# A change to a kernel

A Trainium2 kernel in raw Bass. Each change is traced through the code before it is run; then its result is given, and at the end why.

## The inputs

The reference program's inputs, by name, type and shape:

~~~text
L0_attn_Z_in: float32 [4, 256, 256]
L0_attn_A_l: float32 [32, 32]
L0_attn_r_l: float32 [1]
L0_attn_B_l: float32 [32, 32]
L0_attn_C_l: float32 [32, 32]
L0_ffn_rn_pre1: float32 [256]
L0_ffn_rn_pre2: float32 [256]
L0_ffn_rn_post1: float32 [256]
L0_ffn_rn_post2: float32 [256]
L0_ffn_rn_post: float32 [256]
L0_ffn_w_gate: float32 [256, 1024]
L0_ffn_w_up: float32 [256, 1024]
L0_ffn_w_down: float32 [1024, 256]
L0_ffn_router_w: float32 [256, 8]
L0_ffn_router_scale: float32 [256]
L0_ffn_per_expert_scale: float32 [8]
L0_ffn_we_gate: float32 [8, 256, 128]
L0_ffn_we_up: float32 [8, 256, 128]
L0_ffn_we_down: float32 [8, 128, 256]
L1_attn_w_dkv: float32 [128, 256]
L1_attn_w_q: float32 [256, 256]
L1_attn_w_uk: float32 [256, 128]
L1_attn_w_uv: float32 [256, 128]
L1_attn_w_o: float32 [256, 256]
L1_ffn_wg: float32 [256, 8]
L1_ffn_w1: float32 [8, 128, 256]
L1_ffn_w2: float32 [8, 256, 128]
~~~

## The kernel

This version passes the check below. Parts that the changes do not touch are left out, as marked.

~~~python
from collections import namedtuple
from contextlib import ExitStack
import concourse.bass as bass
from concourse import mybir
F32 = mybir.dt.float32
F32R = mybir.dt.float32r
U32 = mybir.dt.uint32
ALU = mybir.AluOpType
ACT = mybir.ActivationFunctionType
AX = mybir.AxisListType
P = 128
D = 256
# ... lines 13 to 15 left out
BLK = BT * P
KC = D // P
E = 8
J0 = 8
U0 = J0 + E
U1 = E
# ... lines 22 to 25 left out
HEADS = 16
HD = D // HEADS
SLOT = 32
SEQ = 256
LAG = 2
STAGES = ["ffn0", "attn0", "ffn0", "ffn1", "attn1", "ffn1"]
NORMS = [(0, 0), (0, 1), (1, 0), (2, 0), (1, 1), (2, 1), (3, 0), (3, 1), (4, 0), (4, 1), (5, 0), (5, 1)]
HOSTED = (1, 2)
BY_ACT = 7
WA = 2 * D + 2 * P + D + D + 2 * D
W_Q, W_C, W_K, W_V, W_O = 0, 2 * D, 3 * D, 4 * D, 5 * D
PAIRS = HEADS // 2
PAIR = 2 * HD
K_ROWS = 3 * PAIR
ONE_COL = K_ROWS + 4
GROUP = 4
TURN = 7
SUM = 14
OUT_STEPS = (28, 30, 33, 35, 37, 39)
V_STEPS = (25, 41)
# ... lines 46 to 59 stand in the diff
            return ctx.enter_context(nc.sbuf_tensor(name, shape, dt))
        def sem(name):
            return ctx.enter_context(nc.semaphore(name))
        ps = ctx.enter_context(nc.psum_tensor("ps", [P, 8, 512], F32))
        x = sb("x", [P, TILES, D])
        z2 = sb("z", [P, 2, BT, D])
        zh = sb("zh", [P, KC, BLK], F32R)
        zl = sb("zl", [P, KC, BLK], F32R)
        w1_h = sb("w1_h", [P, E, 2 * D], F32R)
        w1_l = sb("w1_l", [P, E, 2 * D], F32R)
        NST = 2
        stage = sb("stage", [P, NST, 3 * D])
        stage1 = stage
        wr_raw = sb("wr_raw", [P, 2, KC, E])
        wr_h = sb("wr_h", [P, 2, KC, P], F32R)
        wr_l = sb("wr_l", [P, 2, KC, P], F32R)
        pre_c = sb("pre_c", [P, 3, KC])
        post_b = sb("post_b", [P, 3 * D + E])
        ident = sb("ident", [P, P])
        cap_c = sb("cap_c", [P, 1])
        iota_b = sb("iota_b", [P, BT * E])
        gel = sb("gel", [P, 2, BLK])
        act32 = sb("act32", [P, 2, BLK])
        ah = sb("ah", [P, NA, BLK], F32R)
        al = sb("al", [P, NA, BLK], F32R)
# ... lines 85 to 98 left out
        small = sb("small", [SA, BLK])
# ... lines 100 to 115 left out
        a0 = sb("a0", [SA, 3 * SA])
        r0c = sb("r0c", [P, 1])
        m0 = sb("m0", [P, 2, P])
        pt = sb("pt", [SA, SA])
        mt = macc[:, :, :].rearrange("p (s c) d -> p s c d", c=2)
        att = comb[:, :, :].rearrange("p (s c) d -> p s c d", c=2)
        with ExitStack() as first:
            def sb0(name, shape, dt=F32R):
                return first.enter_context(nc.sbuf_tensor(name, shape, dt))
            w0u_h = sb0("w0u_h", [P, U0, KC, 2, P])
            w0u_l = sb0("w0u_l", [P, U0, KC, 2, P])
            w0d_h = sb0("w0d_h", [P, U0, D])
            w0d_l = sb0("w0d_l", [P, U0, D])
        wa_h = sb("wa_h", [P, WA], F32R)
        wa_l = sb("wa_l", [P, WA], F32R)
        bias = sb("bias", [P, 3 * P])
        ch = sb("ch", [P, BLK], F32R)
        cl = sb("cl", [P, BLK], F32R)
        qh = sb("qh", [P, 2, BLK], F32R)
        ql = sb("ql", [P, 2, BLK], F32R)
# ... lines 136 to 143 stand in the diff
        wa_raw = va[:, :, :, :].rearrange("p t h s -> p (t h s)")[:, 0:WA]
        rows_raw = pbt[:, :, :, :].rearrange("p g j q -> p (g j q)")[K_ROWS:P, 0:2 * SEQ]
        ot = [b[:, :, :].rearrange("p s (g q) -> p (s g) q", q=SEQ) for b in (gel, act32)]
# ... lines 147 to 152 stand in the diff
        x_in_s = [sem(f"x_loaded{b}") for b in range(3)]
        ident_s = sem("ident_loaded")
        pre_s = sem("pre_weights_loaded")
        const_s = sem("consts_loaded")
        stage_s = [sem(f"stage_loaded{i}") for i in range(NST)]
        out_s = sem("out_stored")
        x_half_s = sem("x_first_tiles_done")
        setup_pool = sem("setup_pool")
        wr_split = sem("router_split")
        w_hi = sem("weights_hi")
        w_lo = sem("weights_lo")
        bn_s = sem("ln_stats")
        mv_s = sem("ln_mean_var")
        zse_s = sem("ln_var_eps")
        zs_s = sem("ln_scale")
        mean_n_s = sem("ln_mean_negated")
        shift_z_s = sem("ln_shift")
        z_s = sem("z_ready")
        zt_s = sem("zt_ready")
        zh_s = sem("zh_ready")
# ... lines 173 to 193 left out
        rms_e_s = sem("rms_eps_added")
        rd_s = sem("dense_rms_ready")
        rm_s = sem("moe_rms_ready")
        rc_s = sem("sum_rms_ready")
        dn_s = sem("dense_normed")
        mn_s = sem("moe_normed")
        comb_s = sem("sum_ready")
        fin_s = sem("ffn_out_ready")
        x_s = [sem(f"x_done{b}") for b in range(2)]
        a0_set = sem("attn0_setup")
        pt_ps_s = sem("attn0_bc_in_psum")
        mt_ps_s = sem("attn0_mt_in_psum")
        px_ps_s = sem("attn0_px_in_psum")
        mt_s = sem("attn0_mt")
        px_s = sem("attn0_px")
        sc_ps_s = sem("attn0_scores_in_psum")
        att_s = sem("attn0_relu")
        attz_s = sem("attn0_corner")
        xz_s = sem("attn0_xz")
        o0_s = sem("attn0_out_in_psum")
# ... lines 214 to 225 stand in the diff
        wah_s = sem("attn1_weights_hi")
        wal_s = sem("attn1_weights_lo")
        q_ps = sem("q_in_psum")
        qh_s = sem("q_hi")
        ql_s = sem("q_lo")
        c_ps = sem("ckv_in_psum")
        ch_s = sem("ckv_hi")
        cl_s = sem("ckv_lo")
        k_ps = sem("k_in_psum")
        kh_s = sem("k_hi")
        kl_s = sem("k_lo")
        v_ps = sem("v_in_psum")
        v_s = sem("v_ready")
        s_ps = sem("scores_in_psum")
        sm_s = sem("scores_biased")
        shz_s = sem("shift_constants")
        shh_s = sem("shift_hi")
        shl_s = sem("shift_lo")
        sht_ps = sem("shift_t_in_psum")
        sht_s = sem("shift_t_ready")
        t_ps = sem("scores_t_in_psum")
# ... lines 247 to 259 left out
        plan, blocks = [], {"ffn0": 0, "ffn1": 0, "attn1": 0}
        chain = [(s, kind) for s, kind in enumerate(stages) if kind != "attn0"]
# ... lines 262 to 281 left out
        def units(st, b, kind):
            return {"ffn0": U0, "ffn1": U1}[kind] * ({"ffn0": st.d0, "ffn1": st.d1}[kind] + b * (st.kind == kind))
        def before(st, b):
            return st.kind if b else st.before
        attn1_p = [st.p for st in plan if st.kind == "attn1"][0]
        blocks_before_attn1 = [st.d1 for st in plan if st.kind == "attn1"][0] if "attn1" in stages else 0
        def prepare_at(st, b):
            return 5 if b == 0 else 4
        last_ffn0 = max(st.s for st in plan if st.kind == "ffn0")
# ... lines 291 to 302 left out
        def head(hd):
            return hd // 2 % SLOTS, hd % 2
        def pair_scores(gp):
            bank = ps[:, gp % 2, :]
            return bank[:, 0:SEQ], bank[:, SEQ:2 * SEQ], ps[:, MISC_BANK, 0:SEQ]
        def turned_bank(hd):
            return 3 + hd % 2
        def out_bank(n, t):
            return PV_BANK if t and n == 3 else OUT_BANK
        @block.sync
        def _(sp):
            def load_x(b):
                parts = 1 if b else 2
                for i in range(parts):
                    lo, hi = BT * b + BT * i // parts, BT * b + BT * (i + 1) // parts
                    sp.dma_start(x[:, lo:hi, :], x_in[P * lo:P * hi, :].rearrange("(t p) d -> p t d", p=P))\
                      .then_inc(x_in_s[2 * i + b], 16)
            def store(lo, hi):
                sp.dma_start(out[P * lo:P * hi, :].rearrange("(t p) d -> p t d", p=P), x[:, lo:hi, :]).then_inc(out_s, 16)
            def write(b, m, kind):
                hi, lo, hi_s, lo_s = ((qh, ql, qh_s, ql_s), (kh, kl, kh_s, kl_s))[kind]
                sp.wait_ge(hi_s, 2 * b + m + 1)
                sp.wait_ge(lo_s, 2 * b + m + 1)
                for i, src in enumerate((hi, lo)):
# ... lines 327 to 340 stand in the diff
                for part, hl in enumerate((0, 0, 1)):
# ... lines 342 to 348 stand in the diff
                    sp.wait_ge(w_lo, u - NST + 1)
                src, n = (w0[u], 3 * D) if u < U0 else (w1[u - U0], 2 * D)
                sp.dma_start(stage[:, u % NST, 0:n], src).then_inc(stage_s[u % NST], 16)
                if u == NST - 1:
                    load_x(1)
            if "attn1" in stages:
                for b in range(2):
                    sp.wait_ge(x_s[b], last_ffn0 + 1)
# ... lines 357 to 365 stand in the diff
                    read(h)
                for m, kind in ((0, 0), (0, 1), (1, 0), (1, 1)):
                    write(1, m, kind)
                for h in range(4, 8):
                    read(h)
            sp.wait_ge(x_s[0], len(stages))
            store(0, BT)
            sp.wait_ge(x_half_s, 1)
            store(BT, BT + 2)
            sp.wait_ge(x_s[1], len(stages))
            store(BT + 2, TILES)
            sp.wait_ge(out_s, 48)
        @block.gpsimd
        def _(pool):
            nc.gpsimd.memset(half[:, :], -0.5).then_inc(setup_pool, 1)
            nc.gpsimd.memset(wr_h[:, :, :, :].bitcast(F32), 0.0).then_inc(setup_pool, 1)
            nc.gpsimd.memset(wr_l[:, :, :, :].bitcast(F32), 0.0).then_inc(setup_pool, 1)
            pool.wait_ge(setup_pool, 1)
            state = {"rms": 0}
            def ln_scale(p):
                if p >= norms:
                    return
                kind = stages[NORMS[p][0]]
                if kind == "ffn0":
                    mul, add = 1.0 + RMS_EPS, RMS_EPS * LN_EPS
                else:
                    mul, add = 1.0, LN_EPS
                pool.wait_ge(mv_s, p + 1)
                if p:
                    pool.wait_ge(zs_s, p)
                nc.gpsimd.tensor_scalar(zs_e[:, :], mv[:, :, 1], mul, add, ALU.mult, ALU.add).then_inc(zse_s, 1)
                pool.wait_ge(zse_s, p + 1)
                if p:
                    pool.wait_ge(z_s, p)
                if p >= BY_ACT:
                    nc.gpsimd.tensor_scalar(mean_n[:, :], mv[:, :, 0], -1.0, None, ALU.mult).then_inc(mean_n_s, 1)
                nc.gpsimd.tensor_tensor(zs[:, :], zs_e[:, :], half[:, :], ALU.pow).then_inc(zs_s, 1)
                if p >= BY_ACT:
                    pool.wait_ge(mean_n_s, p - BY_ACT + 1)
                    pool.wait_ge(zs_s, p + 1)
                    nc.gpsimd.tensor_tensor(shift_z[:, :], mean_n[:, :], zs[:, :], ALU.mult).then_inc(shift_z_s, 1)
            def rms(i, squares, ready, fb, mul, add):
                pool.wait_ge(squares, fb + 1)
                nc.gpsimd.tensor_scalar(ssq_e[:, i, :], ssq[:, i, :], mul, add, ALU.mult, ALU.add).then_inc(rms_e_s, 1)
                state["rms"] += 1
                pool.wait_ge(rms_e_s, state["rms"])
                nc.gpsimd.tensor_tensor(rinv[:, i, :], ssq_e[:, i, :], half[:, :], ALU.pow).then_inc(ready, 1)
            def moe_rms(fb):
                rms(1, msq_s, rm_s, fb, 1.0 / D, RMS_EPS)
            def sum_rms(fb):
                rms(2, csq_s, rc_s, fb, 4.0 / D, 4.0 * RMS_EPS)
            def hidden_lo(st, b):
# ... lines 418 to 423 stand in the diff
                    nc.gpsimd.tensor_tensor(al[:, slot, :], act32[:, n % 2, :], ah[:, slot, :].bitcast(F32),
                                            ALU.subtract).then_inc(al1_s, 1)
                    if before(st, b) == "ffn0" and c == 1:
                        moe_rms(f0 - 1)
                    if before(st, b) == "ffn0" and c == 4:
                        sum_rms(f0 - 1)
                    if c == prepare_at(st, b):
                        ln_scale(norm(st, b) + 1)
                    if st.k + b == 1 and c >= U1 - WL and "attn1" in stages:
                        i = c - (U1 - WL)
                        cols = slice(i * WA // WL, (i + 1) * WA // WL)
                        if i == 0:
                            pool.wait_ge(wah_s, 1)
                        nc.gpsimd.tensor_tensor(wa_l[:, cols], wa_raw[:, cols], wa_h[:, cols].bitcast(F32),
                                                ALU.subtract).then_inc(wal_s, 1)
            def mask(hd):
                pool.wait_ge(exp_s, hd + 1)
# ... lines 441 to 453 stand in the diff
                    if st.kind == "ffn1":
                        hidden_lo(st, b)
                    elif st.kind == "ffn0":
                        fb = st.k + b
                        if fb:
                            moe_rms(fb - 1)
                            sum_rms(fb - 1)
                        ln_scale(fb * 2 if fb else 1)
                        rms(0, dsq_s, rd_s, fb, 1.0 / D, RMS_EPS)
                        if hosted(fb) is not None:
# ... lines 464 to 474 stand in the diff
                if st.kind == "ffn1" and st.k == 0 and "attn1" in stages:
                    pool.wait_ge(wal_s, WL)
                    nc.gpsimd.memset(va[:, :, :, :], 0.0).then_inc(wal_s, 1)
                    pool.wait_ge(wal_s, WL + 1)
                    nc.gpsimd.memset(va[:, :, :, HD:HD + 1], 1.0).then_inc(wal_s, 1)
                    nc.gpsimd.memset(shift[:, :, :, :], 0.0).then_inc(shz_s, 1)
                    pool.wait_ge(shz_s, 1)
                    nc.gpsimd.memset(shift[:, :, :, ONE_COL:ONE_COL + 1], 1.0).then_inc(shz_s, 1)
        @block.tensor
        def _(pe):
            def split3(o, lh, ll, rh, rl, start, stop, **kw):
                pe.matmul(o, lh, rh, start=start, stop=False, **kw)
                pe.matmul(o, ll, rh, start=False, stop=False, **kw)
                return pe.matmul(o, lh, rl, start=False, stop=stop, **kw)
            def transposes(p):
                pe.wait_ge(z_s, p + 1)
                if p == attn1_p + 1:
                    for done in (qh_s, ql_s):
                        pe.wait_ge(done, 2)
# ... lines 494 to 521 left out
            def block_start(st, b):
# ... lines 523 to 526 left out
                if before(st, b) != "attn1":
# ... lines 528 to 574 left out
            def down0(n):
# ... lines 576 to 580 left out
                if c == J0 and fb == 0 and "attn0" in stages:
                    pe.wait_ge(a0_set, 3)
                if c == J0:
                    pe.wait_ge(tk, TK * routed["ffn0", fb] + 1)
                    if hosted(fb) is not None:
                        pe.wait_ge(x_s[hosted(fb)], 2)
# ... lines 587 to 597 left out
            def ffn1(st):
                k = st.k
                for b in range(2):
                    for c in range(U1):
                        n, fb = U1 * (k + b) + c, k + b
                        last_out = before(st, b) == "attn1"
# ... lines 604 to 633 left out
            def down1(n):
                c, slot = n % U1, (U0 * f0 + n) % NA
# ... lines 636 to 638 left out
                if "attn1" in stages and n == U1 * 2:
                    pe.wait_ge(yt_s, 8)
                for t in range(BT):
                    mm = split3(ps[:, 6 - 2 * (n % 2) + t // 2, (t % 2) * D:(t % 2 + 1) * D],
                                ah[:, slot, t * P:(t + 1) * P], al[:, slot, t * P:(t + 1) * P],
                                w1_h[:, c, D:], w1_l[:, c, D:], True, True)
                mm.then_inc(down1_s, 1)
            def attn1(st):
# ... lines 647 to 654 left out
                pe.wait_ge(acc_s, E * f0 + U1 * st.d1 - 1)
# ... lines 656 to 665 left out
                for s in range(4 * HEADS + SUM):
                    if s < 4 * HEADS:
                        scores(s)
                    if TURN <= s < 4 * HEADS + TURN:
                        scores_t(s - TURN)
# ... lines 671 to 709 left out
                    pe.wait_ge(kl_s, 2)
                w = W_K + m * P
                split3(ps[:, k_bank(b, m), :], wa_h[:, w:w + P], wa_l[:, w:w + P], ch[:, :], cl[:, :], True, True)\
                    .then_inc(k_ps, 1)
            def project_v(n):
                if n == 1:
                    pe.wait_ge(qh_s, 1)
                    pe.wait_ge(ql_s, 1)
                elif n == 2:
                    pe.wait_ge(qh_s, 4)
                    pe.wait_ge(ql_s, 4)
                elif n == 3:
                    pe.wait_ge(yt_s, 2)
                for i in range(2):
                    t = 2 * (n % 2) + i
                    mm = split3(ps[:, v_bank(n), i * D:(i + 1) * D], ch[:, t * P:(t + 1) * P],
                                cl[:, t * P:(t + 1) * P], wa_h[:, W_V:W_V + D], wa_l[:, W_V:W_V + D], True, True)
                mm.then_inc(v_ps, 1)
            def scores(hd):
                gp, e = divmod(hd, 2)
# ... lines 730 to 737 stand in the diff
                    if gp >= 2:
                        pe.wait_ge(sm_s, 2 * gp - 3)
                    pe.matmul(both, qs[0:K_ROWS, slot, 0:P], k_both[:, :, 0:P], start=True, stop=True)
                elif gp:
                    pe.wait_ge(sm_s, 2 * gp)
                pe.matmul(second[e], qs[0:K_ROWS, slot, P:SEQ], k_both[:, e, :], start=True, stop=True).then_inc(s_ps, 1)
            def shift_turn(g):
                if g == 0:
                    pe.wait_ge(shz_s, 2)
                    pe.wait_ge(ch_s, 2)
                    pe.wait_ge(cl_s, 2)
                    pe.wait_ge(acc_s, E * f0 + U1 * blocks_before_attn1)
                pe.wait_ge(shl_s, g + 1)
                if g:
                    pe.wait_ge(sht_s, g)
                for i in range(4):
                    mm = pe.transpose(ps[:, 2, i * P:(i + 1) * P], shift[:, g % 2, i, :], ident[:, :])
                mm.then_inc(sht_ps, 1)
            def scores_t(hd):
# ... lines 757 to 763 stand in the diff
                    pe.wait_ge(kh_s, 4)
                    pe.wait_ge(kl_s, 4)
                pe.wait_ge(sht_s, hd // GROUP + 1)
                if hd >= 2:
                    pe.wait_ge(exp_s, hd - 1)
                pe.matmul(ps[:, bank, 0:P], ks[:, slot, e, P:SEQ], qs[:, slot, P:SEQ],
                          start=True, stop=True)
                pe.matmul(ps[:, bank, P:3 * P], ks[:, slot, e, 0:P], qs[:, slot, :],
                          start=True, stop=True).then_inc(t_ps, 1)
            def pv(g, c):
                n, gi = divmod(g, 4)
                if c == 0:
                    pe.wait_ge(cap_s, GROUP * (g + 1))
                    if gi == 0:
                        pe.wait_ge(v_s, n + 1)
                    if g:
                        pe.wait_ge(ot_s, g)
                for j in range(4):
                    o = ps[SLOT * j:SLOT * (j + 1), PV_BANK, g % 2 * SEQ + c * P:(g % 2 + 1) * SEQ]
                    mm = pe.matmul(o, va[:, 2 * (n % 2) + c, 4 * gi + j, :],
# ... lines 784 to 847 left out
            for st in plan:
                {"ffn0": ffn0, "ffn1": ffn1, "attn1": attn1}[st.kind](st)
# ... lines 850 to 852 left out
        def _(act):
            def weights_hi(u):
                act.wait_ge(stage_s[u % NST], 16 * (u // NST + 1))
                raw = stage[:, u % NST, :]
                if u < U0:
                    if u == 0:
                        act.wait_ge(pre_s, 16)
                    for kc in range(KC):
                        nc.scalar.activation(w0u_h[:, u, kc, :, :], raw[:, kc * D:(kc + 1) * D], ACT.Copy,
                                             scale=pre_c[:, int(u >= J0), kc:kc + 1])
                    nc.scalar.activation(w0d_h[:, u, :], raw[:, 2 * D:3 * D], ACT.Copy).then_inc(w_hi, 1)
                else:
                    nc.scalar.activation(w1_h[:, u - U0, :], raw[:, 0:2 * D], ACT.Copy).then_inc(w_hi, 1)
            def normalise(p):
# ... lines 867 to 869 left out
                for t in range(BT):
                    a = nc.scalar.activation(z2[:, b, t, :], x[:, BT * b + t, :], ACT.Identity, bias=shift_z[:, t:t + 1],
                                             scale=zs[:, t:t + 1])
                a.then_inc(z_s, 1)
            def z_hi(p):
                for kc in range(KC):
                    act.wait_ge(zt_s, KC * (zt_count(p) - 1) + kc + 1)
                    nc.scalar.activation(zh[:, kc, :], ps[:, kc, :], ACT.Copy).then_inc(zh_s, 1)
            def squares(i, src, wait, before, done):
# ... lines 879 to 881 left out
                for t in range(BT):
                    a = nc.scalar.activation(sq[:, t, :], src(t), ACT.Square, accum_out=ssq[:, i, t:t + 1])
                a.then_inc(done, 1)
            def logits_t_out(n, bank):
                act.wait_ge(lgt_ps_s, n + 1)
                nc.scalar.activation(lgt, ps[0:E, bank, :], ACT.Copy).then_inc(lgt_s, 1)
# ... lines 888 to 895 left out
            def act_hi(n):
# ... lines 897 to 899 left out
                nc.scalar.activation(ah[:, n % NA, :], act32[:, n % 2, :], ACT.Copy).then_inc(ah_s, 1)
# ... lines 901 to 907 left out
            def ffn0(st):
                p, k = st.p, st.k
                for b in range(2):
                    for c in range(U0):
# ... lines 912 to 927 left out
                        if fb == 3 and c < U1:
# ... lines 929 to 943 left out
            def ffn1(st):
                p, k = st.p, st.k
                for b in range(2):
                    for c in range(U1):
                        n, fb = U1 * (k + b) + c, k + b
                        if c == 0:
                            left_hi(st, b)
                            if before(st, b) != "attn1":
                                z_hi(p + b)
                            if before(st, b) == "attn1":
# ... lines 954 to 956 left out
                        act.wait_ge(h1_s, n + 1)
                        if n >= NA:
                            act.wait_ge(down1_s, n - NA + 1)
                        if n >= 2:
                            act.wait_ge(al1_s, n - 1)
                        elif n == 0 and f0:
                            act.wait_ge(al_s, U0 * f0)
                        if c == 0 and before(st, b) == "attn1":
                            act.wait_ge(ob_ps, 8)
                        nc.scalar.activation(act32[:, n % 2, :], ps[:, n % 3, :], ACT.Relu)
                        nc.scalar.activation(ah[:, (U0 * f0 + n) % NA, :], ps[:, n % 3, :], ACT.Relu).then_inc(ah1_s, 1)
                        if c == (1 if before(st, b) == "ffn0" else 2):
                            exps(routed["ffn1", fb])
                        if before(st, b) == "ffn0" and c == 1:
                            moe_squares(f0 - 1)
                        if before(st, b) == "ffn0" and c == 4:
                            sum_squares(f0 - 1)
                        if c == prepare_at(st, b) + 1 and p + b + 1 < norms:
                            normalise(p + b + 1)
# ... lines 976 to 987 stand in the diff
                    act.wait_ge(written_s[0][m], 32)
                nc.scalar.activation(qh[:, m, :], ps[:, q_bank(b, m), :], ACT.Copy, scale=-(HD ** -0.5)).then_inc(qh_s, 1)
            def c_hi(b):
                act.wait_ge(c_ps, b + 1)
                nc.scalar.activation(ch[:, :], ps[:, c_bank(b), :], ACT.Copy).then_inc(ch_s, 1)
            def k_hi(b, m):
                act.wait_ge(k_ps, 2 * b + m + 1)
                if b:
                    act.wait_ge(written_s[1][m], 32)
                nc.scalar.activation(kh[:, m, :], ps[:, k_bank(b, m), :], ACT.Copy).then_inc(kh_s, 1)
            def v_out(n):
                act.wait_ge(v_ps, n + 1)
                act.wait_ge(wal_s, WL + 2)
                if n >= 2:
                    act.wait_ge(pv_ps, 4 * (n - 1))
                t = 2 * (n % 2)
                nc.scalar.activation(va[:, t:t + 2, :, 0:HD], ps[:, v_bank(n), :].rearrange("p (t h d) -> p t h d", t=2, d=HD),
                                     ACT.Copy).then_inc(v_s, 1)
            def attn1(st):
                p = st.p
                z_hi(p)
                c_hi(0)
                q_hi(0, 0)
                q_hi(0, 1)
                k_hi(0, 0)
                k_hi(0, 1)
                normalise(p + 1)
                z_hi(p + 1)
                v_out(0)
                v_out(1)
# ... lines 1018 to 1029 stand in the diff
                            if s - HEADS * n == OUT_STEPS[3 * t + 1] + 1:
                                out_hi(n, t)
                    if s % GROUP == 1 and GROUP < s < 4 * HEADS + GROUP:
# ... lines 1033 to 1040 stand in the diff
                        out_t((s - SUM) // GROUP)
                    if s - 1 in V_STEPS:
                        v_out(2 + V_STEPS.index(s - 1))
                    if s == Z_STEP + 1 and st.after:
                        z_hi(p + 2)
# ... lines 1046 to 1059 stand in the diff
                if g >= SLOTS // 2:
                    act.wait_ge(t_ps, GROUP * (g - SLOTS // 2 + 1))
                nc.scalar.activation(qs[K_ROWS:P, slot:slot + 2, :],
                                     ps[K_ROWS:P, 2, :].rearrange("p (a q) -> p a q", a=2), ACT.Copy).then_inc(sht_s, 1)
            def probs(hd):
                act.wait_ge(t_ps, hd + 1)
                if hd >= 8:
                    act.wait_ge(pv_ps, hd // GROUP - 1)
                nc.scalar.activation(pbt[:, hd // GROUP % 2, hd % GROUP, :], ps[:, turned_bank(hd), 0:3 * P], ACT.Exp,
                                     scale=-1.0).then_inc(exp_s, 1)
            def out_t(g):
                act.wait_ge(pv_ps, g + 1)
                if g >= 8:
                    act.wait_ge(ob_ps, 2 * (g // 4 - 1))
                nc.scalar.activation(ot[g // 4 % 2][:, g % 4, :], ps[:, PV_BANK, g % 2 * SEQ:(g % 2 + 1) * SEQ], ACT.Copy).then_inc(ot_s, 1)
            def out_hi(n, t):
                act.wait_ge(o2_ps, 2 * n + t + 1)
                nc.scalar.activation(oth[n][:, t, :, :].rearrange("p c q -> p (c q)"), ps[:, out_bank(n, t), 0:D], ACT.Copy)\
                  .then_inc(oth_s, 1)
            def attn0_mt(a, i):
                act.wait_ge(mt_ps_s, 2 * a + i + 1)
                nc.scalar.activation(mt[:, i, :, :], ps[:, 7, :], ACT.Copy).then_inc(mt_s, 1)
# ... lines 1082 to 1084 left out
            act.dma_start(pre_c[:, :, :], pre).then_inc(pre_s, 16)
            act.dma_start(ident[:, :], ident_in).then_inc(ident_s, 16)
            act.dma_start(wr_raw[:, :, :, :], wr).then_inc(const_s, 16)
            act.dma_start(a0[:, :], att0).then_inc(const_s, 16)
            act.dma_start(r0c[:, :], r0.partition_broadcast(P)).then_inc(const_s, 16)
            act.dma_start(cap_c[:, :], cap_in).then_inc(const_s, 16)
            act.dma_start(iota_b[:, :], iota_in.partition_broadcast(P)).then_inc(const_s, 16)
            act.dma_start(post_b[:, :], posts.partition_broadcast(P)).then_inc(const_s, 16)
            if "ffn0" in stages:
                weights_hi(0)
            for st in plan:
                {"ffn0": ffn0, "ffn1": ffn1, "attn1": attn1}[st.kind](st)
        @block.vector
        def _(dve):
# ... lines 1099 to 1115 left out
            def router_weights():
                dve.wait_ge(const_s, 16 * N_SETUP)
                dve.wait_ge(pre_s, 16)
                dve.wait_ge(setup_pool, 3)
# ... lines 1120 to 1127 left out
            def ln_stats(p):
# ... lines 1129 to 1131 left out
                else:
                    dve.wait_ge(x_s[b], s)
# ... lines 1134 to 1144 left out
            def normalise(p):
                b = NORMS[p][1]
                dve.wait_ge(zs_s, p + 1)
                if p >= 2:
                    last = last_norm(p)
                    if stages[NORMS[last][0]] == "attn0":
# ... lines 1151 to 1170 left out
            def shift_logits(n, top):
# ... lines 1172 to 1176 left out
                V.tensor_tensor(lsh[:, :, :], lg[:, :, :], mx[:, :, 0:1].broadcast_to([P, BT, E]),
# ... lines 1178 to 1184 left out
                for r in range(top):
                    i = V.tensor_tensor(eq[:, :, :, r], iota_b[:, :].rearrange("p (t e) -> p t e", t=BT),
                                        mif[:, :, r:r + 1].broadcast_to([P, BT, E]), ALU.is_equal)
# ... lines 1188 to 1190 left out
            def expert_weights(n, kind, slot):
# ... lines 1192 to 1199 left out
                tstep(V.tensor_tensor(gs[:, :, :], em[:, :, :], erec[:, :].rearrange("p (t o) -> p t o", o=1)
                                      .broadcast_to([P, BT, E]), ALU.mult))
                tdone()
                if kind == "ffn0":
                    pes = post_b[:, 3 * D:3 * D + E].rearrange("p (o e) -> p o e", o=1).broadcast_to([P, BT, E])
                    tstep(V.tensor_tensor(aff[:, slot, :, :], gs[:, :, :], pes, ALU.mult))
                else:
# ... lines 1207 to 1211 left out
                    tstep(V.scalar_tensor_tensor(aff[:, slot, :, :], gs1[:, :, :], 0.5, selm[:, :, :], ALU.mult, ALU.mult))
                assert steps["tk"] == TK * (n + 1)
            def accumulate(sums, ready, count, total, e, base, slot, n_tk):
# ... lines 1215 to 1219 left out
                for t in range(BT):
                    o = ps[:, base + t // 2, (t % 2) * D:(t % 2 + 1) * D]
                    a = aff[:, slot, t, e:e + 1]
# ... lines 1223 to 1257 left out
            def moe_norm(fb):
                dve.wait_ge(rm_s, fb + 1)
                dve.wait_ge(dn_s, fb + 1)
                if fb:
                    dve.wait_ge(x_s[(fb - 1) % 2], x_count(fb - 1))
# ... lines 1263 to 1268 left out
            def finish0(fb, b):
# ... lines 1270 to 1277 left out
                V.tensor_tensor(xb, xb, tmp[:, :, :], ALU.add).then_inc(x_s[b], 1)
# ... lines 1279 to 1289 left out
            def prepare(p, part):
                if p < norms and not (part and p >= BY_ACT):
                    (normalise if part else ln_stats)(p)
            def ffn0(st):
                p, k = st.p, st.k
                for b in range(2):
                    for c in range(U0):
# ... lines 1297 to 1313 left out
                        if fb == 0 and c == 3 and "attn0" in stages:
                            attn0_setup()
                        if fb == 3 and c < U1:
# ... lines 1317 to 1358 left out
            def ffn1(st):
                p, k = st.p, st.k
                for b in range(2):
                    for c in range(U1):
                        n, fb = U1 * (k + b) + c, k + b
                        after_ffn0, after_attn1 = (before(st, b) == kind for kind in ("ffn0", "attn1"))
# ... lines 1365 to 1392 left out
                if st.after is None:
                    for i in (3, 2, 1):
                        acc1(U1 * (k + 2) - i)
            def stage_of(fb):
                return [st.s for st in plan if st.kind == "ffn1" and st.k == fb // 2 * 2][0]
            def acc1(n):
                fb, e = divmod(n, U1)
                b, base, total = fb % 2, 6 - 2 * (n % 2), E * f0 + n
                dve.wait_ge(down1_s, n + 1)
                if e == 0:
                    dve.wait_ge(tk, TK * (routed["ffn1", fb] + 1))
                    dve.wait_ge(x_s[b], stage_of(fb))
                if total:
                    dve.wait_ge(acc_s, total)
                for t in range(BT):
# ... lines 1408 to 1410 left out
                    if t == 1 and n == U1 * blocks["ffn1"] - 1:
                        i.then_inc(x_half_s, 1)
                i.then_inc(acc_s, 1)
                if e == E - 1:
                    dve.wait_ge(acc_s, total + 1)
                    V.memset(mark[:, :], 0.0).then_inc(x_s[b], 1)
            def q_lo(b, m):
# ... lines 1418 to 1420 left out
                V.scalar_tensor_tensor(ql[:, m, :], ps[:, q_bank(b, m), :], -(HD ** -0.5), qh[:, m, :].bitcast(F32),
# ... lines 1422 to 1431 left out
            def attn1(st):
# ... lines 1433 to 1474 left out
            def bias_min(hd):
                dve.wait_ge(s_ps, hd + 1)
                if hd == 0:
                    dve.wait_ge(sel_in_s, 32)
                both, *second = pair_scores(hd // 2)
                e, row = hd % 2, hd % GROUP // 2 * 2
                parts = [(second[e], slice(P, 3 * P), row + 1, e)]
                if e == 0:
                    parts = [(both[:, P * j:P * (j + 1)], slice(0, P), row, j) for j in range(2)] + parts
                for s, cols, c, j in parts:
                    i = V.tensor_tensor_reduce(s, s, bias[:, cols], 1.0, FAR, ALU.add, ALU.min,
                                               nmin[:, hd // GROUP % 2, c, j:j + 1])
                i.then_inc(sm_s, 1)
            def shifts(g):
                cols = shift[:, g % 2, :, :]
                return nmin[:, g % 2, :, :], cols[:, :, K_ROWS:K_ROWS + 2], cols[:, :, K_ROWS + 2:K_ROWS + 4]
# ... lines 1491 to 1502 left out
            def out_norm(n, t):
# ... lines 1504 to 1508 left out
                V.reciprocal(rec[:, t, :], o[:, :, HD]).then_inc(rec_s, 1)
                dve.wait_ge(rec_s, c)
                V.tensor_tensor(on[:, t, :].rearrange("p (h d) -> p h d", d=HD), o[:, :, 0:HD],
                                rec[:, t, :].rearrange("p (h o) -> p h o", o=1).broadcast_to([P, HEADS, HD]),
# ... lines 1513 to 1518 left out
            def out_add(p, n, t):
# ... lines 1520 to 1523 left out
                if t == 1 and n % 2:
                    dve.wait_ge(yt_s, c)
                    V.memset(mark[:, :], 0.0).then_inc(x_s[n // 2], 1)
# ... lines 1527 to 1545 left out
            def attn0_add(a, i):
# ... lines 1547 to 1549 left out
                V.tensor_tensor(xb, xb, ps[:, 6 + i, :].rearrange("p (t d) -> p t d", t=2), ALU.add)                 .then_inc(x_s[a] if i else upd_s, 1)
            prepare(0, 0)
            prepare(0, 1)
            for st in plan:
                if st.kind == "ffn0" and st.k == 0:
                    weights_lo(0)
                {"ffn0": ffn0, "ffn1": ffn1, "attn1": attn1}[st.kind](st)
def kernel(**inputs):
    import numpy as np
    import concourse.bacc as bacc
    from concourse.bass_utils import run_bass_kernel_spmd
    a = {k: np.asarray(v) for k, v in inputs.items()}
    f = {k[7:]: v for k, v in a.items() if k.startswith("L0_ffn_")}
    dense = [f[n].reshape(KC, P, J0, P) for n in ("w_gate", "w_up")]
    dense = np.stack(dense).transpose(3, 2, 1, 0, 4)
    moe = [f[n].reshape(E, KC, P, P) for n in ("we_gate", "we_up")]
    moe = np.stack(moe).transpose(1, 3, 2, 0, 4)
    down = np.concatenate([f["w_down"].reshape(J0, P, D), f["we_down"]])
    w0 = np.concatenate([np.concatenate([dense, moe]).reshape(U0, P, 2 * D), down], axis=2)
    w1u = a["L1_ffn_w1"].reshape(E, P, KC, P).transpose(0, 3, 2, 1).reshape(E, P, D)
    w1 = np.concatenate([w1u, a["L1_ffn_w2"].transpose(0, 2, 1)], axis=2)
    wr = np.stack([f["router_w"].reshape(KC, P, E), a["L1_ffn_wg"].reshape(KC, P, E)]).transpose(2, 0, 1, 3)
    pre = np.stack([f[n].reshape(KC, P) for n in ("rn_pre1", "rn_pre2", "router_scale")]).transpose(2, 0, 1)
    posts = np.concatenate([f["rn_post1"], f["rn_post2"], f["rn_post"], f["per_expert_scale"]])
    att0 = np.concatenate([a["L0_attn_A_l"].T, a["L0_attn_B_l"], a["L0_attn_C_l"]], axis=1)
    cap = np.full((P, 1), 3.4028235e38, np.float32)
    cap[P - 1] = 0.0
    t = {n: a["L1_attn_" + n].T for n in ("w_q", "w_dkv", "w_uk", "w_uv", "w_o")}
    chunks = {n: v.reshape(-1, P, v.shape[1]).transpose(1, 0, 2).reshape(P, -1) for n, v in t.items()}
    wa = np.concatenate([chunks[n] for n in ("w_q", "w_dkv", "w_uk", "w_uv", "w_o")], axis=1)
    rows = np.zeros((P - K_ROWS, 2, SEQ), np.float32)
# ... lines 1581 to 1587 stand in the diff
    arrays = {
# ... lines 1589 to 1595 stand in the diff
    args = [nc.dram_tensor(f"in_{k}_dram", v.shape, mybir.dt.from_np(v.dtype), kind="ExternalInput").ap()
            for k, v in arrays.items()]
    out = nc.dram_tensor("out_dram", (TOKENS, D), F32, kind="ExternalOutput").ap()
    split_out = nc.dram_tensor("split_out", (2, 2, 2, D, BLK), F32, kind="Internal").ap()
    program(nc, *args, split_out, out)
    got = run_bass_kernel_spmd(nc, [{f"in_{k}_dram": v for k, v in arrays.items()}], core_ids=[0])
    return got.results[0]["out_dram"].reshape(4, SEQ, D)
~~~

## The check

Each version is built for the chip and then run in the instruction-level simulator with its race detector on. The run must end, and the outputs must be finite and agree with the reference within bounds. A version can fail by a data race, a semaphore race, a deadlock, NaN or inf, wrong values, a read of memory that it has not written, or a refusal by the build. The simulator fills memory that was never written with NaN and refuses most reads of bytes that still belong to an earlier tile. The race detector takes semaphore waits and drains, with what follows from them, as order. Queue order serves between TensorE's matmuls and transposes, except in the row-tile case below; on another engine it does not order a compute instruction's write after an earlier compute instruction's read, whatever the distance. It also counts as data races, when nothing orders them, two engines on one PSUM bank and 32-partition quadrant, reads included; two matmuls from different row tiles of one tiling mode into one bank and quadrant; and two Pool instructions in which different Q7 cores both read or both write the same 16 partitions, the cores being counted from each operand's start partition. A wait on an engine's compute instruction covers its earlier compute instructions. Most reads of SBUF or PSUM bytes last written under another tensor's name are refused, padding included.

## Change 1, to the kernel above

~~~diff
--- before.py
+++ after.py
@@ -46,14 +46,14 @@
 LN_STEPS = (57, 61)
 Z_STEP = 66
 HALF = PAIRS // 2
-SLOTS = 8
-AHEAD = 6
+SLOTS = 16
 STACKED = 16 * 9
+HALVES = SLOTS // HALF
 Stage = namedtuple("Stage", "s kind p gap k before after d0 d1")
 FAR = 3.0e38
 NA = 3
 N_SETUP = 6
-def program(nc, x_in, w0, w1, wr, pre, posts, att0, r0, ident_in, cap_in, iota_in, wa, rows_in, zeros_in, bias_in, split_out, out,
+def program(nc, x_in, w0, w1, wr, pre, posts, att0, r0, ident_in, cap_in, iota_in, wa, rows_in, bias_in, split_out, out,
             stages=STAGES):
     with ExitStack() as ctx:
         def sb(name, shape, dt=F32):
@@ -136,8 +136,6 @@
         kh, kl = ah, al
         qs = sb("qs", [P, SLOTS, SEQ], F32R)
         ks = sb("ks", [P, SLOTS, 2, SEQ], F32R)
-        q_raw = sb("q_raw", [P, 2, HALF, SEQ])
-        k_raw = sb("k_raw", [P, 2, HALF, 2, SEQ])
         va = sb("va", [P, BT, HEADS, SLOT])
         pbt = sb("pbt", [P, 2, 4, 3 * P])
         shift = macc[:, :, :].rearrange("p t d -> p (t d)").rearrange("p (s c m) -> p s c m", s=2, c=4)
@@ -147,6 +145,7 @@
         on = comb[:, 0:2, :]
         oth, otl = [[t[:, i, :].rearrange("p (t c q) -> p t c q", t=2, c=KC) for t, i in ((a, 2), (a, 2), (a, 2), (q, 0))]
                     for a, q in ((ah, qh), (al, ql))]
+        pad = sb("pad", [P, 2 * SEQ], F32R)
         mark = sb("mark", [P, 1])
         nmin = sb("nmin", [P, 2, 4, 2])
         rec = sb("rec", [P, 2, HEADS])
@@ -214,12 +213,12 @@
         upd_s = sem("attn0_updated")
         wa_s = sem("attn1_weights_loaded")
         sel_in_s = sem("attn1_consts_loaded")
-        zero_s = sem("k_raw_zeroed")
+        zero_s = sem("k_stacks_zeroed")
         written_s = [[sem(f"{kind}_written{m}") for m in range(2)] for kind in "qk"]
-        stack_s = [sem(f"stacks_loaded{m}") for m in range(2)]
-        pair_s = sem("k_pair_ready")
-        q_pair_s = sem("q_pair_ready")
-        rows_s = sem("k_rows_ready")
+        rows_s = sem("k_rows_rounded")
+        pad_zero_s = sem("zeros_ready")
+        pad_s = sem("k_rows_spread")
+        stack_s = [sem(f"stacks_loaded{i}") for i in range(HALVES)]
         zth_ps = sem("half_zt_ready")
         zhh_s = sem("half_zh_ready")
         zlh_s = sem("half_zl_ready")
@@ -327,14 +326,14 @@
                     sp.dma_start(split_out[kind, i, b, P * m:P * (m + 1), :], src[:, m, :].bitcast(F32))\
                       .then_inc(written_s[kind][m], 16)
             def read(h):
-                n, m, i = h // 2, h % 2, h % 2
+                n, m, i = h // 2, h % 2, h % HALVES
                 b, cols, rows = n // 2, slice(n % 2 * SEQ, (n % 2 + 1) * SEQ), slice(P * m, P * (m + 1))
-                if h >= 2:
-                    sp.wait_ge(pair_s, HALF * (h - 1))
-                    sp.wait_ge(q_pair_s, HALF * (h - 1))
+                slots = slice(HALF * i, HALF * (i + 1))
+                if h >= HALVES:
+                    sp.wait_ge(t_ps, 2 * HALF * (h - HALVES + 1))
                 sp.wait_ge(written_s[0][m], 32 * (b + 1))
                 for part, hl in enumerate((0, 1, 0)):
-                    sp.dma_start(q_raw[PAIR * part:PAIR * (part + 1), i, :, :],
+                    sp.dma_start(qs[PAIR * part:PAIR * (part + 1), slots, :].bitcast(F32),
                                  split_out[0, hl, b, rows, cols].rearrange("(a r) q -> r a q", r=PAIR))\
                       .then_inc(stack_s[i], 16)
                 sp.wait_ge(written_s[1][m], 32 * (b + 1))
@@ -342,7 +341,7 @@
                     src = split_out[1, hl, b, rows, cols].rearrange("(a e r) q -> e r a q", e=2, r=HD)
                     for e in range(2):
                         r = PAIR * part + HD * e
-                        sp.dma_start(k_raw[r:r + HD, i, :, e, :], src[e]).then_inc(stack_s[i], 16)
+                        sp.dma_start(ks[r:r + HD, slots, e, :].bitcast(F32), src[e]).then_inc(stack_s[i], 16)
             load_x(0)
             for u in range(U0 + U1):
                 if u >= NST:
@@ -357,9 +356,18 @@
                 sp.dma_start(wa_raw, wa).then_inc(wa_s, 16)
                 sp.dma_start(bias[:, :], bias_in).then_inc(sel_in_s, 16)
                 sp.dma_start(rows_raw, rows_in).then_inc(sel_in_s, 16)
-                sp.dma_start(k_raw[0:K_ROWS, :, :, :, :].rearrange("p i a e q -> p (i a e q)"),
-                             zeros_in.partition_broadcast(K_ROWS)).then_inc(zero_s, 16)
-                sp.wait_ge(zero_s, 16)
+                sp.wait_ge(pad_zero_s, 1)
+                for part in range(3):
+                    for e in range(2):
+                        r = PAIR * part + HD * (1 - e)
+                        sp.dma_start(ks[r:r + HD, :, e, :].bitcast(F32),
+                                     pad[0:HD, 0:SEQ].bitcast(F32).rearrange("p (o q) -> p o q", o=1)
+                                     .broadcast_to([HD, SLOTS, SEQ])).then_inc(zero_s, 16)
+                sp.wait_ge(rows_s, 1)
+                sp.dma_start(ks[K_ROWS:P, :, :, :].rearrange("p s e q -> p s (e q)").bitcast(F32),
+                             pad[K_ROWS:P, :].bitcast(F32).rearrange("p (o q) -> p o q", o=1)
+                             .broadcast_to([P - K_ROWS, SLOTS, 2 * SEQ])).then_inc(pad_s, 16)
+                sp.wait_ge(zero_s, 6 * 16)
                 for m, kind in ((0, 0), (1, 0), (0, 1), (1, 1)):
                     write(0, m, kind)
                 for h in range(4):
@@ -418,6 +426,10 @@
                 for c in range(U1):
                     n = U1 * (st.k + b) + c
                     slot = (U0 * f0 + n) % NA
+                    if n == U1 and "attn1" in stages:
+                        for i in range(2):
+                            pool.wait_ge(x_s[i], last_ffn0 + 1)
+                        nc.gpsimd.memset(pad[0:HD, :].bitcast(F32), 0.0).then_inc(pad_zero_s, 1)
                     pool.wait_ge(ah1_s, n + 1)
                     if n >= NA:
                         pool.wait_ge(down1_s, n - NA + 1)
@@ -441,13 +453,6 @@
                 both = pbt[:, hd // 4 % 2, hd % 4, 0:2 * P].rearrange("p (c q) -> p c q", c=2)
                 nc.gpsimd.affine_select(both, both, pattern=[[0, 2], [1, P]], compare_op=ALU.is_ge, fill=0.0, base=0,
                                         channel_multiplier=-1).then_inc(cap_s, 1)
-            def round_pair(gp):
-                h, slot = gp // HALF, gp % SLOTS
-                if gp % HALF == 0:
-                    pool.wait_ge(stack_s[h % 2], STACKED * (h // 2 + 1))
-                if gp >= SLOTS:
-                    pool.wait_ge(t_ps, 2 * (gp - SLOTS) + 2)
-                nc.gpsimd.tensor_copy(ks[0:K_ROWS, slot, :, :], k_raw[0:K_ROWS, h % 2, gp % HALF, :, :]).then_inc(pair_s, 1)
             ln_scale(0)
             for st in plan:
                 for b in range(2):
@@ -464,11 +469,7 @@
                             ln_scale(fb * 2 + 1)
                     elif b == 0:
                         ln_scale(st.p + 1)
-                        for gp in range(AHEAD):
-                            round_pair(gp)
                         for hd in range(4 * HEADS):
-                            if hd % 2 == 0 and hd // 2 + AHEAD < 4 * PAIRS:
-                                round_pair(hd // 2 + AHEAD)
                             if hd == LN_STEPS[0] - TURN + 1:
                                 ln_scale(st.p + 2)
                             mask(hd)
@@ -730,8 +731,9 @@
                 slot, k_both = gp % SLOTS, ks[0:K_ROWS, gp % SLOTS, :, :]
                 both, *second = pair_scores(gp)
                 if e == 0:
-                    pe.wait_ge(pair_s, gp + 1)
-                    pe.wait_ge(q_pair_s, gp + 1)
+                    if gp % HALF == 0:
+                        h = gp // HALF
+                        pe.wait_ge(stack_s[h % HALVES], STACKED * (h // HALVES + 1))
                     if gp == 0:
                         for done in (kh_s, kl_s):
                             pe.wait_ge(done, 3)
@@ -757,7 +759,7 @@
                 slot, e = head(hd)
                 bank = turned_bank(hd)
                 if hd == 0:
-                    pe.wait_ge(rows_s, 2)
+                    pe.wait_ge(pad_s, 16)
                     pe.wait_ge(qh_s, 3)
                     pe.wait_ge(ql_s, 3)
                 if hd == 1:
@@ -976,12 +978,9 @@
                         if fb == 1 and c == 2 and "attn1" in stages:
                             act.wait_ge(wa_s, 16)
                             nc.scalar.activation(wa_h[:, :], wa_raw, ACT.Copy).then_inc(wah_s, 1)
-                        if fb == 1 and c in (4, 5) and "attn1" in stages:
+                        if fb == 1 and c == 4 and "attn1" in stages:
                             act.wait_ge(sel_in_s, 32)
-                            slots = slice((c - 4) * SLOTS // 2, (c - 3) * SLOTS // 2)
-                            nc.scalar.activation(ks[K_ROWS:P, slots, :, :].rearrange("p s e q -> p s (e q)"),
-                                                 rows_raw.rearrange("p (o q) -> p o q", o=1)
-                                                 .broadcast_to([P - K_ROWS, SLOTS // 2, 2 * SEQ]), ACT.Copy).then_inc(rows_s, 1)
+                            nc.scalar.activation(pad[K_ROWS:P, :], rows_raw, ACT.Copy).then_inc(rows_s, 1)
             def q_hi(b, m):
                 act.wait_ge(q_ps, 2 * b + m + 1)
                 if b:
@@ -1018,12 +1017,8 @@
                 c_hi(1)
                 q_hi(1, 0)
                 k_hi(1, 0)
-                for gp in range(2):
-                    round_q(gp)
                 q_hi(1, 1)
                 k_hi(1, 1)
-                for gp in range(2, AHEAD):
-                    round_q(gp)
                 for s in range(4 * HEADS + SUM):
                     for n in range(3):
                         for t in range(2):
@@ -1033,8 +1028,6 @@
                         shift_out(s // GROUP - 1)
                     if TURN <= s < 4 * HEADS + TURN:
                         probs(s - TURN)
-                        if s % 2 == 0 and (s - TURN) // 2 + AHEAD < 4 * PAIRS:
-                            round_q((s - TURN) // 2 + AHEAD)
                     if s == LN_STEPS[1]:
                         normalise(p + 2)
                     if s > SUM and (s - SUM) % GROUP == 1:
@@ -1046,14 +1039,6 @@
                 if st.after != "ffn1":
                     out_hi(3, 0)
                     out_hi(3, 1)
-            def round_q(gp):
-                h, slot = gp // HALF, gp % SLOTS
-                if gp % HALF == 0:
-                    act.wait_ge(stack_s[h % 2], STACKED * (h // 2 + 1))
-                if gp >= SLOTS:
-                    act.wait_ge(t_ps, 2 * (gp - SLOTS) + 2)
-                nc.scalar.activation(qs[0:K_ROWS, slot, :], q_raw[0:K_ROWS, h % 2, gp % HALF, :], ACT.Copy)\
-                  .then_inc(q_pair_s, 1)
             def shift_out(g):
                 slot, _ = head(GROUP * g)
                 act.wait_ge(sht_ps, g + 1)
@@ -1581,7 +1566,6 @@
     for e in range(2):
         rows[e, e] = rows[2 + e, e] = -1.0
     rows[ONE_COL - K_ROWS] = -0.0625 * np.arange(SEQ)
-    zeros = np.zeros(PAIRS * BLK, np.float32)
     q, j = np.arange(SEQ)[:, None], np.arange(SEQ)[None, :]
     far = np.where(j <= q, -0.0625 * j, FAR).astype(np.float32)
     bias = np.concatenate([far[:P, :P], far[P:, :]], axis=1)
@@ -1589,7 +1573,7 @@
         "x": a["L0_attn_Z_in"].reshape(TOKENS, D), "w0": w0, "w1": w1, "wr": wr, "pre": pre, "posts": posts,
         "att0": att0, "r0": a["L0_attn_r_l"], "ident": np.eye(P, dtype=np.float32), "cap": cap,
         "iota": np.tile(np.arange(E, dtype=np.float32), BT), "wa": wa,
-        "rows": rows.reshape(P - K_ROWS, 2 * SEQ), "zeros": zeros, "bias": bias,
+        "rows": rows.reshape(P - K_ROWS, 2 * SEQ), "bias": bias,
     }
     arrays = {k: np.ascontiguousarray(v) for k, v in arrays.items()}
     nc = bacc.Bacc("TRN2", target_bir_lowering=False, num_devices=1)
~~~

### Trace

1. The diff, in order.
 - Constants: `SLOTS` 8→16, `AHEAD` dropped, `HALVES = SLOTS // HALF`; `zeros_in` leaves the signature.
 - SBUF: `q_raw` and `k_raw` go, `pad` [P, 512] F32R comes.
 - Semaphores: `pair_s`, `q_pair_s` go; `pad_zero_s`, `pad_s` come; `stack_s` has `HALVES` members.
 - SP `read`: DMAs land in `qs`/`ks` themselves, waiting on `t_ps`.
 - SP setup: six zero DMAs and one row DMA, all from `pad`.
 - Pool: a memset of `pad[0:HD]`; `round_pair` and its calls go.
 - PE: `scores` waits on `stack_s`, `scores_t` on `pad_s`.
 - ACT: rounded rows go to `pad[96:128]`; `round_q` and its calls go.
 - Host: the zeros array goes.

2. Space. Old: `qs` 8 KiB, `ks` 16, `q_raw` 8, `k_raw` 16, which is 48 KiB. New: `qs` 16, `ks` 32, again 48. `pad` adds 2 KiB. The region shared with the first-layer weights holds 32+32+16+16 = 96 KiB; the tensors printed after it, through `pbt`, come to 14+1.5+4+8+48+8+12 = 95.5 KiB, so `pad` spans 95.5 to 97.5 and grows the peak by under 2 KiB. Base allocations are partly in left-out lines 85-98 and 100-115, so no total can be formed.

3. Indices of `read`. `HALF` = 8//2 = 4, `HALVES` = 16//4 = 4. h=0: slots 0-3, `stack_s[0]`; h=3: slots 12-15, `stack_s[3]`; h=4: slots 0-3 again; h=7: slots 12-15. PE uses slot `gp % 16` with h = gp//4: gp=0 slot 0, gp=15 slot 15, gp=16 slot 0, gp=31 slot 15. They agree. Each read issues 3 + 3·2 = 9 DMAs, 144 = `STACKED`; PE waits 144 for h 0-3 and 288 for h 4-7.

4. Could h=4 increments satisfy the wait for h=0? `read(4)` first does `sp.wait_ge(t_ps, 2 * HALF * (h - HALVES + 1))`, 8. That follows PE's wait at 144 in PE order. The first wait therefore always sees only its own nine DMAs.

5. Reuse of slots. For h=4, `t_ps` ≥ 8 means `scores_t(0..7)` finished, the readers of slots 0-3; their `scores` calls are earlier on the in-order TensorE queue, as the Trainium skill's tensor-engine page says of matmuls. For h=7 the wait is 32, heads 24-31, slots 12-15. `shift_out` writes rows 96-127 only, disjoint from the DMA's 0-95; at g=8 it waits `t_ps` ≥ 4, heads 0-3, slots 0 and 1. Right with the new `SLOTS`.

6. Are all of `ks[0:96]` written under that name? For e=0, data rows are 0-15, 32-47, 64-79 and zero rows 16-31, 48-63, 80-95; e=1 is the complement. Zero DMAs cover all 16 slots, and no later read overwrites a zero row. `zero_s` reaches 96, which SP awaits before `write(0, ...)` and the reads, so `stack_s` carries the zeros to PE. Rows 96-127 come from the `pad_s` DMA, awaited at `hd == 0` in `scores_t`, the only matmul reading them.

7. `pad` producers. Pool writes rows 0-15 after both `x_s` ≥ 3; SP waits `pad_zero_s`. ACT writes rows 96-127 after `sel_in_s` ≥ 32, issued by SP after the same `x_s` waits; SP waits `rows_s`. Sources read only those rows. The old weights in the overlapped 0.5 KiB are finished then, the same condition SP uses to load `wa_raw`. Start partitions 0 and 96 are ordinary ones.

8. Deadlock? Pool's memset sits at n=8, b=1 c=0. `x_s[1]` = 3 needs `sum_rms(f0 - 1)`, which Pool issued at b=0 c=4. SP's `rows_s` needs ACT at fb=1 c=4, whose inputs SP has already issued. Reads 0-3 wait on no attention work; `write(1, ...)` needs the second projections, whose ACT steps need `written_s` 32. `read(7)` needs `t_ps` 32, given at s=38, and PE first needs h=7 at head 56. No cycle.

9. What the removed waits ordered. PE's `q_pair_s` covered ACT reads of projection banks: at gp=0, those up to `k_hi(1,0)`. `kh_s` ≥ 3 is that same instruction and is still there. At gp=2 the old wait also covered `q_hi(1,1)` and `k_hi(1,1)`, but `scores` reuses the banks it already wrote. Banks 3 and 4 in `scores_t` keep `qh_s` 3 and `kh_s` 4, and `project_v` keeps `qh_s` 4.

10. Does ACT overwrite `pbt` before its own read of `rows_raw` is ordered? The chain is `rows_s` → SP → DMA → `pad_s` → PE → `t_ps` → `probs`. It closes without queue order. `oth[3]` reuses `qh[:, 0]`: SP's `read(4)` waits `written_s[0][0]` 64, PE waits that stack, and `o2_ps` takes it to ACT. `kh`/`kl`, the names of `ah`/`al`, have the same chain through reads 4 and 5 to the next FFN.

11. `pair_s` also gave DVE, through `s_ps`, an order after Pool's `shift` memsets. PE's `shift_turn` waits `shz_s` 2 itself; the DVE side is in left-out lines 1491-1502, so nothing is concluded.

12. DMA legality. Dtypes are F32 on both sides through `bitcast`, so no cast on SP, which the Trainium skill's DMA page reserves for GpSimd. Broadcasts sit on the source, which may repeat; partitions come from dim 0. Destinations stay inside their tensors.

13. Values. `split_out` holds `qh`, `ql`, `kh`, `kl` bits already rounded to F32R, and rows are rounded in `pad`; a bit copy preserves them. Would the build demand that a F32R matmul operand be written by a rounding instruction? The Trainium skill does not say. The passing `wr_h` is cleared through `.bitcast(F32)`, though by a memset, not a DMA; the question stays open as a risk of refusal.

14. Weighing. Counts, coverage, reuse and cycles all close. The riskiest new access is the direct DMA into `qs`/`ks` slots that PE has used, closed by `sp.wait_ge(t_ps, 2 * HALF * (h - HALVES + 1))`. What remains is a build refusal over operands written by DMA or over 2 KiB, and the unseen DVE wait. The forecast is a pass, with refusal as the main alternative.

Verdict before the run: it passes the check (chance of passing: 62 in 100).

### Result

The version passed the check. It also gave the right result on a Trainium2 chip.

## Why change 1 passed

A near version read memory that it had not written, or went out of bounds:

~~~text
RuntimeError: Attempt to read data for sbuf tensor pad (id: 73) accessed memory that's potentially conflicting with
  - w0d_l (line 124, 
~~~

From that version to this one:

~~~diff
--- before.py
+++ after.py
@@ -217,4 +217,5 @@
         written_s = [[sem(f"{kind}_written{m}") for m in range(2)] for kind in "qk"]
         rows_s = sem("k_rows_rounded")
+        pad_zero_s = sem("zeros_ready")
         pad_s = sem("k_rows_spread")
         stack_s = [sem(f"stacks_loaded{i}") for i in range(HALVES)]
@@ -356,5 +357,5 @@
                 sp.dma_start(bias[:, :], bias_in).then_inc(sel_in_s, 16)
                 sp.dma_start(rows_raw, rows_in).then_inc(sel_in_s, 16)
-                sp.wait_ge(setup_pool, 4)
+                sp.wait_ge(pad_zero_s, 1)
                 for part in range(3):
                     for e in range(2):
@@ -388,5 +389,4 @@
             nc.gpsimd.memset(wr_h[:, :, :, :].bitcast(F32), 0.0).then_inc(setup_pool, 1)
             nc.gpsimd.memset(wr_l[:, :, :, :].bitcast(F32), 0.0).then_inc(setup_pool, 1)
-            nc.gpsimd.memset(pad[0:HD, :].bitcast(F32), 0.0).then_inc(setup_pool, 1)
             pool.wait_ge(setup_pool, 1)
             state = {"rms": 0}
@@ -427,4 +427,8 @@
                     n = U1 * (st.k + b) + c
                     slot = (U0 * f0 + n) % NA
+                    if n == U1 and "attn1" in stages:
+                        for i in range(2):
+                            pool.wait_ge(x_s[i], last_ffn0 + 1)
+                        nc.gpsimd.memset(pad[0:HD, :].bitcast(F32), 0.0).then_inc(pad_zero_s, 1)
                     pool.wait_ge(ah1_s, n + 1)
                     if n >= NA:
~~~

Likely the tightest place is `pad`. The `first` block's four tensors take 32+32+16+16 = 96 KiB, `w0d_l` last. The tensors declared after it reach 95.5 KiB through `pbt`, taking `BT` as 4, so the first 0.5 KiB of `pad` lies on the tail of `w0d_l`.

The passing version fills `pad[0:HD]` only after `pool.wait_ge(x_s[i], last_ffn0 + 1)` for both blocks, a count of 3 each, when the first FFN has finished with its weights. SP reads the zeros only after `sp.wait_ge(pad_zero_s, 1)`.

The near version ran the memset in Pool's setup and let SP wait `setup_pool` 4. The weight split then wrote `w0d_l` over those bytes (its writer is in left-out lines), so SP's read of `pad` met bytes last written under another name. The message names `pad` and `w0d_l`.

The deciding rule is the check's: "Most reads of SBUF or PSUM bytes last written under another tensor's name are refused". The ACT-written rows 96 to 127 are late in both versions, behind `sel_in_s` 32, which SP issues after its own `x_s` waits.

The trace in hindsight. Step 7 decided it: with step 2's 95.5 to 97.5 KiB it ties the overlapped 0.5 KiB to the `x_s` waits. Step 14 nevertheless named the DMA into reused `qs`/`ks` slots as riskiest; that access closes as step 5 says.

Step 8 is false in "Reads 0-3 wait on no attention work": they wait `written_s[0][m]` and `written_s[1][m]` at 32, which follow the attention projections through `write(0, ...)`. No cycle results.

The run settles step 13's doubt about F32R operands written by DMA, and the space doubt of step 2. Step 11 rested on left-out lines; the pass shows no race there.

To carry over. When a new tensor is placed over a region whose earlier tensors are still to be written, add up its offset and check that its first write waits for the last use of those tensors, not only that its reader waits for the write.
